# A change to a kernel

A Trainium2 kernel in raw Bass. Each change is traced through the code before it is run; then its result is given, and at the end why.

## The reference

~~~python
import numpy as np
import jax
import jax.numpy as jnp
def _softmax(x, axis=-1):
    return jax.nn.softmax(x, axis=axis)
def _gelu(x):
    return jax.nn.gelu(x, approximate=True)
def _silu(x):
    return jax.nn.silu(x)
def _sigmoid(x):
    return jax.nn.sigmoid(x)
def _layernorm(x, axis=-1, eps=1e-05):
    m = jnp.mean(x, axis=axis, keepdims=True)
    v = jnp.var(x, axis=axis, keepdims=True)
    return (x - m) / jnp.sqrt(v + eps)
def _scatter_add(tgt, idx, src, axis=0):
    return tgt.at[idx].add(src)
def _segment_sum(src, seg, n):
    return jax.ops.segment_sum(src, seg, n)
kernel_name = 'mk_rec_standalone_d1_rec_r8_705aee'
def setup_inputs(seed: int=0):
    np.random.seed(seed)
    _w = jnp.asarray
    def _rec_inputs():
        import jax
        import jax.numpy as jnp
        _rk = jax.random.key(seed)
        r_input = jax.random.randint(jax.random.fold_in(_rk, 1), (512, 200), 23, 149997, jnp.int32)
        return r_input
    r_input = _rec_inputs()
    def _L0_rec_setup():
        import jax, jax.numpy as jnp
        import numpy as np
        NTOKEN = 18750
        NINP = 64
        NHID = 2 * NINP
        NEDGE = 300000
        B, L = (64, 200)
        def gcn_conv(x, W, b, src, dst, n):
            h = x @ W
            deg = jnp.zeros((n,), h.dtype).at[dst].add(1.0) + 1.0
            dinv = jax.lax.rsqrt(deg)
            norm = dinv[src] * dinv[dst]
            agg = jax.ops.segment_sum(h[src] * norm[:, None], dst, num_segments=n)
            return agg + h * (dinv * dinv)[:, None] + b
        key = jax.random.key(seed)
        ks = jax.random.split(key, 8)
        def xavier(k, shape):
            scale = (2.0 / (shape[0] + shape[1])) ** 0.5
            return scale * jax.random.normal(k, shape, jnp.float32)
        emb = xavier(ks[0], (NTOKEN, NINP)).at[0].set(0.0)
        W1 = xavier(ks[1], (NINP, NHID))
        b1 = jnp.zeros((NHID,), jnp.float32)
        W2 = xavier(ks[2], (NHID, NINP))
        b2 = jnp.zeros((NINP,), jnp.float32)
        edge_index = jax.random.randint(ks[3], (2, NEDGE), 0, NTOKEN, dtype=jnp.int32).astype(jnp.int64)
        inp = jax.random.randint(ks[4], (B, L), 0, NTOKEN, dtype=jnp.int32).astype(jnp.int64)
        input_timestamp = jax.random.randint(ks[5], (B, L), 0, 37500, dtype=jnp.int32).astype(jnp.int64)
        return {'emb': emb, 'W1': W1, 'b1': b1, 'W2': W2, 'b2': b2, 'input': inp, 'input_timestamp': input_timestamp, 'edge_index': edge_index}
    _L0_rec_all = _L0_rec_setup()
    _L0_rec_in = {k: v for k, v in _L0_rec_all.items() if k in ('emb', 'W1', 'b1', 'W2', 'b2', 'input_timestamp', 'edge_index')}
    del _L0_rec_all
    return {'r_input': r_input, 'L0_rec_emb': _L0_rec_in['emb'], 'L0_rec_W1': _L0_rec_in['W1'], 'L0_rec_b1': _L0_rec_in['b1'], 'L0_rec_W2': _L0_rec_in['W2'], 'L0_rec_b2': _L0_rec_in['b2'], 'L0_rec_input_timestamp': _L0_rec_in['input_timestamp'], 'L0_rec_edge_index': _L0_rec_in['edge_index']}
def reference(r_input, L0_rec_emb, L0_rec_W1, L0_rec_b1, L0_rec_W2, L0_rec_b2, L0_rec_input_timestamp, L0_rec_edge_index):
    import jax
    import jax.numpy as jnp
    def _L0_rec_ref(emb, W1, b1, W2, b2, input, input_timestamp, edge_index):
        import jax, jax.numpy as jnp
        import numpy as np
        NTOKEN = 18750
        NINP = 64
        NHID = 2 * NINP
        NEDGE = 300000
        B, L = (64, 200)
        def gcn_conv(x, W, b, src, dst, n):
            h = x @ W
            deg = jnp.zeros((n,), h.dtype).at[dst].add(1.0) + 1.0
            dinv = jax.lax.rsqrt(deg)
            norm = dinv[src] * dinv[dst]
            agg = jax.ops.segment_sum(h[src] * norm[:, None], dst, num_segments=n)
            return agg + h * (dinv * dinv)[:, None] + b
        src, dst = (edge_index[0], edge_index[1])
        h = gcn_conv(emb, W1, b1, src, dst, NTOKEN)
        nodes = gcn_conv(h, W2, b2, src, dst, NTOKEN)
        b_, l_ = input.shape
        return nodes[input.reshape(-1)].reshape(b_, l_, NINP)
    y = _L0_rec_ref(L0_rec_emb, L0_rec_W1, L0_rec_b1, L0_rec_W2, L0_rec_b2, r_input, L0_rec_input_timestamp, L0_rec_edge_index)
    return y
_drawn_inputs = setup_inputs
def setup_inputs(seed=0):
    import zlib
    import numpy as np
    out = dict(_drawn_inputs(seed))
    spreads = {'L0_rec_b1': (0.0, 0.1), 'L0_rec_b2': (0.0, 0.1)}
    factors = {'L0_rec_emb': 8.0, 'L0_rec_W1': 8.0}
    for name, (base, spread) in spreads.items():
        noise = np.random.default_rng([zlib.crc32(name.encode()), seed]).standard_normal(out[name].shape)
        drawn = base * np.exp(spread * noise) if base else spread * noise
        out[name] = jnp.asarray(drawn.astype(out[name].dtype))
    for name, factor in factors.items():
        out[name] = (out[name] * factor).astype(out[name].dtype)
    return out
~~~

## The kernel

This version passes the check below. Parts that the changes do not touch are left out, as marked.

~~~python
from contextlib import ExitStack
import concourse.bass as bass
from concourse import mybir
ALU = mybir.AluOpType
ACT = mybir.ActivationFunctionType
AX = mybir.AxisListType
F32 = mybir.dt.float32
BF16 = mybir.dt.bfloat16
I32 = mybir.dt.int32
I16 = mybir.dt.int16
P = 128
NODES, F, HID, EDGES = 18750, 64, 128, 300000
BATCH, SEQ = 512, 200
# ... lines 14 to 21 stand in the diff
BLOCKS = -(-NODES // P)
BB = 8
NBATCH = 19
# ... lines 25 to 29 left out
CHUNKS, SB = 5, 16
COLS = (1 << SB) // P
ALL = CHUNKS * COLS
EP = 125
EC = EDGES // EP
CE = EC // CHUNKS
OFF = 2
KSHIFT = 15
PADKEY = float(2 ** 127)
TG = 20
HT = TG // 2
GROUPS = -(-(-(-EC * EP // CHUNKS // P)) * CHUNKS // TG)
TILES = GROUPS * TG
W = 2
HB = EC // TG
def gcn_program(nc, r_input, emb, w1, b1, w2, b2, edges, out):
    table = nc.dram_tensor("table", (PADB * P, ROW), BF16, kind="Internal").ap()
    marks = nc.dram_tensor("marks", (2 * P, P), BF16, kind="Internal").ap()
# ... lines 48 to 50 left out
    with ctx:
        def sb(name, shape, dt):
            return ctx.enter_context(nc.sbuf_tensor(name, shape, dt))
        def sem(name):
            return ctx.enter_context(nc.semaphore(name))
# ... lines 56 to 59 left out
        dlo = raw[0:EP, 2 * EC:2 * EC + EC // 2].bitcast(BF16)
        dhi = raw[0:EP, 2 * EC + EC // 2:3 * EC].bitcast(BF16)
        skey = raw[:, 0:TILES]
        sidx = sb("sidx", [P, TILES], I32)
        sdst = raw[:, EC:EC + TILES]
        rel = raw[:, 2 * EC:2 * EC + TILES // 2].bitcast(BF16)
# ... lines 66 to 72 left out
        k_a, k_b = carve(ALL), carve(ALL)
        stage, zt, tnode = carve(BB * F), carve(BB * F), carve(BB * F)
        res = carve(2 * BB * F).rearrange("p (n f) -> p n f", n=2)
        tab = carve(BB * ROW).bitcast(BF16).rearrange("p (s b f) -> p s b f", s=2, f=ROW)
        sgn_t = sb("sgn_t", [P, 7, P], BF16)
# ... lines 78 to 84 stand in the diff
        ohw = oh[:, 0, 0:W * P * HT].rearrange("p (j t) -> p j t", t=HT)
        ring = sb("ring", [P, TG, ROW], BF16)
        gidx = sb("gidx", [P, TG], I32)
        keep = sb("keep", [P, TILES], F32)
        junk = sb("junk", [P, W * P], BF16)
        valid = sb("valid", [1, TILES], F32)
        vgrp = sb("vgrp", [1, GROUPS], F32)
        ngrp = sb("ngrp", [1, 1], I32)
        mask = sb("mask", [P, 2 * P], F32)
        maskt = sb("maskt", [P, 2, P], BF16)
        rlo, rhi = (keep[:, n * (RT // 2):(n + 1) * (RT // 2)].bitcast(BF16) for n in range(2))
        blo = sb("blo", [1, TILES], I16)
        span = sb("span", [1, TILES], I16)
# ... lines 98 to 102 left out
        rowf = sb("rowf", [P, 1], F32)
        ident = sb("ident", [P, P], F32)
        sel = sb("sel", [P, 2, P], BF16)
        zero = sb("zero", [P, BLOCKS], BF16)
# ... lines 107 to 115 left out
        req = sb("req", [P, RT], I32)
        oidx = sb("oidx", [P, 2, ROUND], I32)
        reqkey = sb("reqkey", [P, RT], F32)
        top8 = sb("top8", [P, 8], F32)
        comp = sb("comp", [P, GROUPS * 8], F32)
        ccol = sb("ccol", [P, 2, RCOLS], I32)
        cnt = sb("cnt", [P, 1], F32)
# ... lines 123 to 128 stand in the diff
        xdst = sb("xdst", [P, 1], I32)
        xdsf = sb("xdsf", [P, 1], F32)
        xoh = sb("xoh", [P, P], BF16)
        psum = [ctx.enter_context(nc.psum_tensor(f"ps{i}", [P, 512], F32)) for i in range(8)]
        marks_out = sem("marks_out")
# ... lines 134 to 137 left out
        req_in = sem("req_in")
        iotas = sem("iotas")
# ... lines 140 to 145 stand in the diff
        scaled = sem("scaled")
        part_act = sem("part_act")
# ... lines 148 to 151 left out
        tr_l = sem("tr_l")
        tr_t = sem("tr_t")
        ev_l = sem("ev_l")
        ev_t = sem("ev_t")
        prep = sem("prep")
        bc = sem("bc")
        sorted_ready = sem("sorted_ready")
        idx_ready = sem("idx_ready")
        gathered = [sem(f"gathered{u}") for u in range(TG)]
        oh_ready = sem("oh_ready")
        mm_done = sem("mm_done")
# ... lines 163 to 168 left out
        setup_mm = sem("setup_mm")
# ... lines 170 to 186 left out
        got = [sem(f"got{q}") for q in range(QG)]
        put = [sem(f"put{q}") for q in range(QG)]
        block = ctx.enter_context(nc.Block())
        def batches(eng, body):
            for s in range(2):
                body(s, s, 0)
            with eng.Fori(1, NBATCH // 2) as i:
# ... lines 194 to 200 stand in the diff
        phases = range(8, SB + 1)
        steps = [("sign", 0, k_b, k_a, 0)]
# ... lines 203 to 222 left out
        TO_L, TO_T = (len(turns) + 1) // 2 * CHUNKS, len(turns) // 2 * CHUNKS
        def turn(pe, src, signal):
            for c in range(CHUNKS):
                for q in range(COLS // P):
                    mm = pe.transpose(psum[c][:, q * P:(q + 1) * P],
# ... lines 228 to 242 left out
        class Count:
# ... lines 244 to 246 left out
            def add(self):
# ... lines 248 to 251 left out
        def _(sp):
            sp.dma_start(dst_raw, edges[1].rearrange("(p j) -> p j", p=EP)).then_inc(edge_in, 16)
            sp.dma_start(src_raw, edges[0].rearrange("(p j) -> p j", p=EP)).then_inc(edge_in, 16)
            sp.dma_start(w1s[:, :], w1).then_inc(w_in, 16)
            sp.dma_start(w2s[:, :], w2).then_inc(w_in, 16)
            sp.dma_start(b1s[:, :], b1.rearrange("(h a) -> h a", a=1)).then_inc(w_in, 16)
            sp.dma_start(b2r[:, :], b2.rearrange("(a f) -> a f", a=1).to_broadcast([P, F])).then_inc(w_in, 16)
            sp.dma_start(req[:, :], r_input.rearrange("a b -> (a b)").rearrange("(p t) -> p t", p=P)).then_inc(req_in, 16)
# ... lines 260 to 267 stand in the diff
                    rows = table[bass.ds(g * (BB * P), BB * P), :].rearrange("(b p) f -> p b f", p=P)
# ... lines 269 to 276 stand in the diff
            sp.wait_ge(rows_ready, 1)
            sp.dma_start(last, acc3[(LAST % P):(LAST % P) + 1, LAST // P, :]).then_inc(last_out, 16)
            sp.wait_ge(last_out, 16)
            sp.dma_start(lrow[:, :], last.to_broadcast([P, F])).then_inc(last_in, 16)
            for n, (blk0, blk1) in enumerate(PIECES):
                sp.wait_ge(rows_ready, n + 2)
                sp.dma_start(nodes[blk0 * P:blk1 * P, :].rearrange("(b p) f -> p b f", p=P), acc3[:, blk0:blk1, :]).then_inc(nodes_out, 16)
            sp.dma_start(nodes[FULLB * P:NODES, :], acc3[0:TAIL, FULLB, :]).then_inc(nodes_out, 16)
            rows = out.rearrange("a b f -> (a b) f").rearrange("(p r t) f -> p r (t f)", p=P, t=FILL)
            sp.wait_ge(fill_ready, 1)
            sp.dma_start(rows, fill.unsqueeze(1).to_broadcast([P, RT // FILL, FILL * F])).then_inc(filled, 16)
            sp.wait_ge(filled, 16)
# ... lines 289 to 298 stand in the diff
                    x = acc[:, bass.ds(g * (BB * F), BB * F)].rearrange("p (b f) -> p b f", f=F)
                    r = [res[:, n, :].rearrange("p (b f) -> p b f", f=F) for n in range(2)]
# ... lines 301 to 304 left out
                    pool.tensor_tensor(r[1], r[0], tab[:, s, :, F:2 * F], ALU.subtract).then_inc(part_pool, 1)
                batches(pool, rest)
                pool.wait_ge(tab_out[0], 16 * (NBATCH // 2 + 1) * (layer + 1))
                pool.wait_ge(tab_out[1], 16 * (NBATCH // 2) * (layer + 1))
                if layer:
                    pool.wait_ge(sorted_ready, layer + 1)
                with pool.Fori(0, groups_of(pool, layer)) as i:
                    for u in range(TG):
                        if u % HT == 0:
                            pool.wait_ge(idx_ready, (i + layer * GROUPS) * 2 + (u // HT + 1))
                            pool.sem_inc(held, 1)
                        pool.indirect_dma_start(
                            out=ring[:, u, :], out_offset=None, in_=table,
                            in_offset=bass.IndirectOffsetOnAxis(ap=gidx[:, u:u + 1], axis=0)).then_inc(gathered[u], 16)
# ... lines 319 to 322 left out
            pool.sem_inc(round_done, 1)
            pool.wait_ge(nodes_out, 16 * (len(PIECES) + 1))
            with pool.Fori(0, rounds) as r:
                pool.wait_ge(out_idx, r + 1)
                pool.sem_inc(held, 1)
# ... lines 328 to 349 left out
        def _(act):
# ... lines 351 to 353 left out
            for layer in range(2):
                def parts(g, s, i):
# ... lines 356 to 371 left out
                def nodes_t(g):
                    act.wait_ge(node_tr, g + 1)
                    act.activation(zt[:, :], psum[5][:, :], ACT.Copy).then_inc(node_zt, 1)
# ... lines 375 to 379 left out
                for n, dst in enumerate(turned):
                    for c in range(CHUNKS):
                        act.wait_ge(tr_t, (layer * len(turned) + n) * CHUNKS + c + 1)
                        act.activation(dst[:, c * COLS:(c + 1) * COLS], psum[c][:, 0:COLS], ACT.Copy).then_inc(ev_t, 1)
                    if layer:
                        nodes_t(2 * n + 1)
                        nodes_t(2 * n + 2)
                act.wait_ge(sorted_ready, layer + 1)
                with act.Fori(0, groups_of(act, layer)) as i:
                    for h in range(2):
                        act.wait_ge(mm_done, (i + layer * GROUPS) * TG + (h + 1) * HT)
                        act.copy(gidx[:, h * HT:(h + 1) * HT],
                                 sidx[:, bass.ds(i * TG + h * HT, HT)]).then_inc(idx_ready, 1)
                    if layer == 0:
                        act.wait_ge(taken, i * 2 + 2)
                        act.copy(comp[:, bass.ds(i * 8, 8)], top8[:, :]).then_inc(comp_done, 1)
            act.wait_ge(counts, 1)
            rounds = act.value_load(nreq[0:1, 1:2], min_val=1, max_val=RCOLS // ROUND)
            with act.Fori(0, rounds) as r:
                act.wait_ge(round_done, r + 1)
                act.copy(oidx[:, :, :], ccol[:, :, bass.ds(r * ROUND, ROUND)]).then_inc(out_idx, 1)
        @block.tensor
        def _(pe):
            visits = Count(pe, "pe_visits")
            def sort_turns(rnd, between):
                for n, (ready, src) in enumerate(turns):
                    pe.wait_ge(k_stage, rnd * SORT_STEPS + ready)
                    if n % 2:
                        pe.wait_ge(ev_l, rnd * (TO_L - CHUNKS) + (n + 1) // 2 * CHUNKS)
                    elif n + rnd:
                        pe.wait_ge(ev_t, rnd * TO_T + n // 2 * CHUNKS)
                    turn(pe, src, tr_t if n % 2 else tr_l)
                    if between:
                        between(n)
            def tile_blocks(rnd):
                n = TILES // CHUNKS
                for e in range(2):
                    pe.wait_ge(prep, rnd * (1 + CHUNKS) + 1 + CHUNKS * e)
                    for c in range(CHUNKS):
                        pe.matmul(psum[c][:, 0:n], sel[:, e, :], sblk[:, c * n:(c + 1) * n],
                                  start=True, stop=True).then_inc(bc, 1)
            pe.sem_inc(mm_done, FREE_MM)
            pe.sem_inc(hist_mm, 2)
            pe.wait_ge(const, 2)
            pe.wait_ge(w_in, 64)
            pe.transpose(psum[6][:, 0:F], w1s[:, :], ident[0:F, 0:F]).then_inc(setup_mm, 1)
# ... lines 426 to 455 stand in the diff
                with pe.Fori(0, groups_of(pe, layer)) as i:
                    most = pe.value_load(gspan[0:1, bass.ds(i, 1)], min_val=0, max_val=BLOCKS)
                    with pe.If(most >= W):
                        for u in range(TG):
                            pe.wait_ge(gathered[u], (i + (layer * GROUPS + 1)) * 16)
                        pe.sem_inc(held, 1)
                        with pe.Fori(0, TG) as u:
                            s = pe.value_load(span[0:1, bass.ds(i * TG + u, 1)], min_val=0, max_val=BLOCKS)
                            with pe.If(s >= W):
                                with pe.Fori(W, s + 1) as j:
                                    visits.add()
                                    pe.wait_ge(x_oh, visits.value())
                                    for a in range(PARTS):
                                        mm = pe.matmul(psum[4][:, 0:F], xoh[:, :],
# ... lines 470 to 475 left out
                    for u in range(TG):
# ... lines 477 to 480 left out
                        for w in range(W):
                            for a in range(PARTS):
                                mm = pe.matmul(psum[u % NPS][:, w * F:(w + 1) * F],
                                               ohw[:, w * P:(w + 1) * P, u % HT], ring[:, u, a * F:(a + 1) * F],
                                               start=(a == 0), stop=(a == PARTS - 1))
                        mm.then_inc(mm_done, 1)
                if layer == 0:
                    def node_rows(g):
                        pe.wait_ge(node_st, g * 3 + 1 + 1)
                        for q in range(BB // 2):
                            mm = pe.transpose(psum[5][:, q * P:(q + 1) * P], stage[:, q * P:(q + 1) * P], ident[:, :])
                        mm.then_inc(node_tr, 1)
                        pe.wait_ge(node_zt, g + 1)
                        for q in range(BB // 2):
                            mm = pe.matmul(psum[6][:, q * P:(q + 1) * P], zt[:, q * P:(q + 1) * P], w12[:, :],
                                           start=True, stop=True)
                        mm.then_inc(node_mm, 1)
                    pe.wait_ge(counts_in, 1)
                    pe.transpose(psum[7][0:1, 0:P], cnt[:, 0:1], ident[:, :]).then_inc(count_tr, 1)
                    sort_turns(1, node_rows)
                    tile_blocks(1)
        @block.vector
        def _(dve):
            visits = Count(dve, "dve_visits")
            chain = Count(dve, "dve_chain")
            blk_reg = dve.alloc_register("dve_block")
            at = [0]
            def link(ins):
# ... lines 509 to 524 stand in the diff
            link(dve.memset(acc[:, FULLB * F:], 0.0))
            dve.sem_inc(const, 1)
# ... lines 527 to 535 stand in the diff
            link(dve.tensor_copy(sel[:, 0, :], ident[:, 0:1].to_broadcast([P, P])))
# ... lines 537 to 559 stand in the diff
            dve.tensor_scalar(b1r[:, :], zf[:, :], b1s[:, 0:1], None, ALU.add)
            link(dve.tensor_copy(w1t[:, F:2 * F], psum[6][:, 0:F]))
            dve.sem_inc(const, 1)
            dve.wait_ge(setup_mm, 3)
            dve.tensor_copy(w12[0:F, 0:F], psum[5][0:F, 0:F])
            dve.tensor_copy(w12[F:2 * F, F:2 * F], psum[5][F:2 * F, 0:F])
            link(dve.tensor_copy(c12[:, :], psum[4][:, 0:F]))
            dve.wait_ge(req_in, 16)
            reqf, reqn = k_a[:, 0:RT], k_a[:, RT:2 * RT]
            link(dve.tensor_copy(reqf, req[:, :]))
# ... lines 570 to 603 stand in the diff
            link(dve.reciprocal(dinv[:, :], nwt[:, :]))
            link(dve.tensor_tensor(nwt[:, :], dinv[:, :], dinv[:, :], ALU.mult))
            link(dve.tensor_tensor(nwt[:, :], nwt[:, :], deg[:, :], ALU.mult))
            link(dve.tensor_scalar(nwt[:, :], nwt[:, :], -0.5, 1.5, ALU.mult, ALU.add))
            link(dve.tensor_tensor(dinv[:, :], dinv[:, :], nwt[:, :], ALU.mult))
            dve.wait_ge(emb_in, 32)
            link(dve.tensor_tensor(acc3, acc3, dinv[:, :].unsqueeze(2).to_broadcast([P, PADB, F]), ALU.mult))
            dve.sem_inc(scaled, 1)
# ... lines 612 to 617 left out
            def signed(src, dst, k):
                a, b = (x.rearrange("p (g j) -> p g j", j=P) for x in (src, dst))
                dve.tensor_tensor(b, a, sgn_t[:, k:k + 1, :].to_broadcast([P, ALL // P, P]), ALU.mult).then_inc(k_stage, 1)
# ... lines 621 to 626 left out
            def node_stage(g):
                wait_if(dve, node_mm, g)
                d3 = dinv[:, g * BB:(g + 1) * BB].unsqueeze(2).to_broadcast([P, BB, F])
                dve.tensor_tensor(b3(stage), acc3[:, g * BB:(g + 1) * BB, :], d3, ALU.mult).then_inc(node_st, 1)
            def node_next(g):
                d3 = dinv[:, g * BB:(g + 1) * BB].unsqueeze(2).to_broadcast([P, BB, F])
                dve.wait_ge(node_mm, g + 1)
# ... lines 634 to 639 stand in the diff
                for what, k, src, dst, before in steps:
                    if before:
                        dve.wait_ge(k_stage, rnd * SORT_STEPS + before)
# ... lines 643 to 648 left out
                            due = None
                    else:
# ... lines 651 to 656 stand in the diff
                                dve.wait_ge(tr_l, rnd * TO_L + (k - 8) * CHUNKS + c + 1)
                                dve.tensor_tensor(dst[:, c * COLS:(c + 1) * COLS], psum[c][:, 0:COLS],
                                                  sgn_l[:, k - 8, :], ALU.mult).then_inc(ev_l, 1)
                            dve.wait_ge(ev_l, rnd * (TO_L - CHUNKS) + (k - 7) * CHUNKS)
                        else:
# ... lines 662 to 667 stand in the diff
                    link(dve.tensor_copy(skey.bitcast(F32).rearrange("p (r c) -> p r c", c=CHUNKS)[:, :, c], psum[c][:, 0:rows]))
                if nodes_too:
# ... lines 670 to 676 stand in the diff
                for c in range(CHUNKS):
                    cut = slice(c * rows, (c + 1) * rows)
                    dve.wait_ge(bc, (2 * rnd) * CHUNKS + c + 1)
                    dve.tensor_scalar(blo[0:1, cut], psum[c][0:1, 0:rows], float(-OFF), None, ALU.add)
                    dve.scalar_tensor_tensor(out=rel[:, cut], in0=psum[c][:, 0:rows], scalar=float(-P), in1=sdst[:, cut],
                                             op0=ALU.mult, op1=ALU.add).then_inc(prep, 1)
                dve.wait_ge(prep, (rnd + 1) * (1 + CHUNKS))
                for c in range(CHUNKS):
                    cut = slice(c * rows, (c + 1) * rows)
                    dve.wait_ge(bc, (2 * rnd + 1) * CHUNKS + c + 1)
                    link(dve.scalar_tensor_tensor(out=span[0:1, cut], in0=psum[c][0:1, 0:rows], scalar=float(-OFF),
                                                  in1=blo[0:1, cut], op0=ALU.add, op1=ALU.subtract))
                link(dve.tensor_reduce(gspan[0:1, :], span[0:1, :].rearrange("p (g t) -> p g t", t=TG), AX.X, ALU.max))
                link(dve.tensor_scalar(valid[:, :], skey[0:1, :].bitcast(F32), PADKEY, None, ALU.is_lt))
                link(dve.tensor_reduce(vgrp[:, :], valid[:, :].rearrange("p (g t) -> p g t", t=TG), AX.X, ALU.max))
                link(dve.tensor_reduce(vgrp[:, 0:1], vgrp[:, :], AX.X, ALU.add))
                link(dve.tensor_scalar(ngrp[:, :], vgrp[:, 0:1], 1.0, None, ALU.max))
                dve.sem_inc(sorted_ready, 1)
            sort(0, False)
# ... lines 696 to 701 stand in the diff
                    with dve.If(most >= W):
                        dve.wait_ge(added, (i + base) * TG + FREE_PS)
                        dve.sem_inc(held, 1)
                        with dve.Fori(0, TG) as u:
                            s = dve.value_load(span[0:1, bass.ds(i * TG + u, 1)], min_val=0, max_val=BLOCKS)
                            with dve.If(s >= W):
                                first = dve.value_load(blo[0:1, bass.ds(i * TG + u, 1)], min_val=0, max_val=BLOCKS - 1)
                                chain.add()
                                dve.tensor_scalar(xdst[:, :], skey[:, bass.ds(i * TG + u, 1)], KSHIFT, None,
                                                  ALU.logical_shift_right).then_inc(x_chain, 1)
# ... lines 712 to 730 left out
                    for u in range(TG):
# ... lines 732 to 743 left out
                        if layer == 0 and u == 8:
                            dve.wait_ge(taken, i * 2 + 2)
                            dve.sem_inc(held, 1)
                            dve.match_replace(reqkey[:, :], top8[:, :], reqkey[:, :], 0.0).then_inc(taken, 1)
                        first = firsts[u % HT]
                        dve.wait_ge(mm_done, (i + base) * TG + (u + 1 + FREE_MM))
                        dve.wait_ge(added, (i + base) * TG + (u + FREE_PS))
                        window = acc[:, bass.ds(first * F, W * F)]
                        dve.tensor_tensor(window, psum[u % NPS][:, 0:W * F], window, ALU.add).then_inc(added, 1)
                        if layer == 0:
                            dve.wait_ge(flagged, i * TG + (u + 1))
                            dve.scalar_tensor_tensor(
                                out=junk[:, :], in0=ohw[:, :, u % HT], scalar=1.0,
                                in1=wanted[:, bass.ds(first * P, W * P)], op0=ALU.mult, op1=ALU.mult,
                                accum_out=keep[:, bass.ds(i * TG + u, 1)]).then_inc(flagged, 1)
                if layer == 0:
                    dve.wait_ge(added, GROUPS * TG + FREE_PS)
                    dve.wait_ge(flagged, GROUPS * TG + 1)
                    dve.sem_inc(node_st, 1)
                    dve.wait_ge(comp_done, GROUPS + 1)
                    cb = comp[:, 0:RCOLS].bitcast(I32)
                    t0, t1 = k_a[:, 0:RCOLS], k_a[:, RCOLS:2 * RCOLS]
                    link(dve.tensor_scalar(ccol[:, 0, :], cb, (1 << KSHIFT) - 1, None, ALU.bitwise_and))
                    link(dve.tensor_scalar(t0.bitcast(I32), cb, KSHIFT, 1023, ALU.logical_shift_right, ALU.bitwise_and))
                    link(dve.tensor_scalar(t1, t0.bitcast(I32), -1.0, pbase[:, 0:1], ALU.mult, ALU.add))
# ... lines 769 to 772 left out
                    dve.sem_inc(counts_in, 1)
# ... lines 774 to 776 left out
                    link(dve.tensor_scalar(nrf[:, 1:1 + RCOLS // ROUND], io_r[0:1, 0:RCOLS // ROUND], float(ROUND), nrf[:, 0:1],
                                           ALU.mult, ALU.is_lt))
                    link(dve.tensor_reduce(nrf[:, 7:8], nrf[:, 1:1 + RCOLS // ROUND], AX.X, ALU.add))
                    link(dve.tensor_scalar(nreq[:, 1:2], nrf[:, 7:8], 1.0, None, ALU.max))
                    dve.sem_inc(counts, 1)
                    far = k_a[:, 0:TILES]
                    link(dve.tensor_scalar(far, rel, float(W * P), None, ALU.is_ge))
                    link(dve.tensor_tensor(keep[:, :], keep[:, :], far, ALU.max))
                    link(dve.memset(k_b, PADKEY))
                    link(dve.copy_predicated(k_b.rearrange("p (c j) -> p j c", c=CHUNKS)[:, 0:TILES // CHUNKS, :],
                                             keep[:, :].bitcast(I32).rearrange("p (j c) -> p j c", c=CHUNKS),
                                             skey.bitcast(F32).rearrange("p (j c) -> p j c", c=CHUNKS)))
                    sort(1, True)
            dve.wait_ge(added, (groups_of(dve, 1) + GROUPS) * TG + FREE_PS)
            for n, (blk0, blk1) in enumerate([(FULLB, BLOCKS)] + PIECES):
                m = blk1 - blk0
                if n == 1:
                    dve.wait_ge(last_in, 16)
                    link(dve.tensor_copy(fill.rearrange("p (t f) -> p t f", f=F), lrow[:, :].unsqueeze(1).to_broadcast([P, FILL, F])))
                    dve.sem_inc(fill_ready, 1)
                link(dve.tensor_tensor(acc3[:, blk0:blk1, :], acc3[:, blk0:blk1, :], dinv[:, blk0:blk1].unsqueeze(2).to_broadcast([P, m, F]), ALU.mult))
                link(dve.tensor_tensor(acc3[:, blk0:blk1, :], acc3[:, blk0:blk1, :], b2r[:, :].unsqueeze(1).to_broadcast([P, m, F]), ALU.add))
                dve.sem_inc(rows_ready, 1)
# ... lines 800 to 814 left out
~~~

## The check

Each version is built for the chip and then run in the instruction-level simulator with its race detector on. The run must end, and the outputs must be finite and agree with the reference within bounds. A version can fail by a data race, a semaphore race, a deadlock, NaN or inf, wrong values, a read of memory that it has not written, or a refusal by the build. The simulator fills memory that was never written with NaN and refuses most reads of bytes that still belong to an earlier tile.

## Change 1, to the kernel above

~~~diff
--- before.py
+++ after.py
@@ -14,8 +14,8 @@
 REQS = BATCH * SEQ
 RT = REQS // P
 LAST = NODES - 1
-OG = 20
-QG = 7
+OG = 10
+QG = 14
 ROUND = OG * QG
 RCOLS = -(-RT // ROUND) * ROUND
 FILL = 25
@@ -78,7 +78,6 @@
         sgn_l = sb("sgn_l", [P, SB - 7, COLS], BF16)
         io_r = sb("io_r", [P, RT], I32)
         it_i = io_r[:, 0:COLS]
-        it_x = sb("it_x", [P, P], I32)
         it_y = sb("it_y", [P, 1], I32)
         iorep = sb("iorep", [P, W * P, HT], BF16)
         oh = sb("oh", [P, 2, (P + BLOCKS) * HT], BF16)
@@ -123,6 +122,8 @@
         nreq = sb("nreq", [1, 2], I32)
         nrf = sb("nrf", [1, 8], F32)
         pbase = sb("pbase", [P, 1], F32)
+        odd = sb("odd", [P, 1], F32)
+        odd_i = sb("odd_i", [P, 1], I32)
         lrow = sb("lrow", [P, F], F32)
         fill = k_a[:, 0:FILL * F]
         xblk = sb("xblk", [P, PADB], F32)
@@ -140,6 +141,7 @@
         const = sem("const")
         hist_oh = sem("hist_oh")
         hist_mm = sem("hist_mm")
+        counted = sem("counted")
         step = sem("step")
         deg_ready = sem("deg_ready")
         root = sem("root")
@@ -194,7 +196,10 @@
                 for s in range(2):
                     body(i * 2 + s, s, i)
             body(NBATCH - 1, 0, NBATCH // 2)
-        REQ_MM = RT // HT + 1
+        TURN_HALVES = [3 if n % 2 else 2 for n in range(17)]
+        R1 = sum(TURN_HALVES)
+        R0 = RT // HT - R1
+        assert R0 % 2 == 0 and R0 > 0
         FREE_MM, FREE_PS = TG, 4
         NPS = 4
         PIECES = [(0, 37), (37, 74), (74, 110), (110, FULLB)]
@@ -260,8 +265,6 @@
             sp.wait_ge(const, 1)
             sp.dma_start(acc3[:, 0:FULLB, :], emb[0:FULLB * P, :].rearrange("(b p) f -> p b f", p=P)).then_inc(emb_in, 16)
             sp.dma_start(acc3[0:TAIL, FULLB, :], emb[FULLB * P:NODES, :]).then_inc(emb_in, 16)
-            sp.wait_ge(const, 5)
-            sp.dma_start(marks.rearrange("(n p) j -> p n j", p=P), maskt[:, :, :]).then_inc(marks_out, 16)
             for layer in range(2):
                 def store(g, s, i):
                     sp.wait_ge(part_act, PARTS * (g + 1 + layer * NBATCH))
@@ -269,8 +272,10 @@
                     sp.dma_start(rows, tab[:, s]).then_inc(tab_out[s], 16)
                 batches(sp, store)
                 if layer == 0:
+                    sp.wait_ge(const, 5)
+                    sp.dma_start(marks.rearrange("(n p) j -> p n j", p=P), maskt[:, :, :]).then_inc(marks_out, 16)
                     sp.wait_ge(marks_out, 16)
-                    sp.wait_ge(sorted_ready, 1)
+                    sp.wait_ge(tr_l, TO_L)
                     sp.wait_ge(tab_out[0], 16 * (NBATCH // 2 + 1))
                     sp.wait_ge(tab_out[1], 16 * (NBATCH // 2))
                     sp.dma_start(wanted, marks.rearrange("(a n) j -> a (n j)", a=1)[:, 0:PADB * P].to_broadcast([P, PADB * P])).then_inc(wanted_in, 16)
@@ -289,10 +294,16 @@
         @block.gpsimd
         def _(pool):
             pool.iota(io_r[:, :], pattern=[[1, RT]], base=0, channel_multiplier=0).then_inc(iotas, 1)
-            pool.iota(it_x[:, 0:P], pattern=[[1, P]], base=0, channel_multiplier=P).then_inc(iotas, 1)
             pool.iota(it_y[:, 0:1], pattern=[[1, 1]], base=0, channel_multiplier=1).then_inc(iotas, 1)
             pool.iota(iorep[:, :, :], pattern=[[1, W * P], [0, HT]], base=0, channel_multiplier=0,
                       allow_small_or_imprecise_dtypes=True).then_inc(iotas, 1)
+            for k in range(SB):
+                dst, bits, q = (sgn_t[:, k, :], 7, k) if k < 7 else (sgn_l[:, k - 7, :], SB - 7, k - 7)
+                pattern = [[0, 1 << (bits - 2 - q)], [1, 2], [1, 2]] if q < bits - 1 else [[1, 2]]
+                if q:
+                    pattern = pattern + [[0, 1 << q]]
+                pool.iota(dst, pattern=[d for d in pattern if d[1] > 1], base=0, channel_multiplier=0,
+                          allow_small_or_imprecise_dtypes=True).then_inc(iotas, 1)
             for layer in range(2):
                 def rest(g, s, i):
                     b = g + layer * NBATCH
@@ -426,30 +437,35 @@
             pe.wait_ge(const, 3)
             pe.matmul(psum[5][:, 0:F], w1t[:, :], w2s[:, :], start=True, stop=True).then_inc(setup_mm, 1)
             pe.matmul(psum[4][:, 0:F], b1r[:, :], w2s[:, :], start=True, stop=True).then_inc(setup_mm, 1)
-            pe.matmul(psum[7][:, 0:BLOCKS], sel[:, 0, :], zero[:, :], start=True, stop=False)
-            with pe.Fori(0, RT // TG) as i:
+            def count_half(bank, parts, h, n):
+                lane = oh[0:parts, h, 0:P * HT].rearrange("p (j t) -> p j t", t=HT)
+                blk = oh[0:parts, h, P * HT:].rearrange("p (j t) -> p j t", t=HT)
+                pe.wait_ge(hist_oh, n)
+                for t in range(HT):
+                    mm = pe.matmul(bank[:, 0:BLOCKS], lane[:, :, t], blk[:, :, t], start=False, stop=False)
+                mm.then_inc(hist_mm, 1)
+            def count_end(bank):
+                pe.matmul(bank[:, 0:BLOCKS], sel[:, 0, :], zero[:, :], start=False, stop=True).then_inc(counted, 1)
+            for bank in (psum[6], psum[7]):
+                pe.matmul(bank[:, 0:BLOCKS], sel[:, 0, :], zero[:, :], start=True, stop=False)
+            with pe.Fori(0, R0 // 2) as i:
                 for h in range(2):
-                    lane = oh[:, h, 0:P * HT].rearrange("p (j t) -> p j t", t=HT)
-                    blk = oh[:, h, P * HT:].rearrange("p (j t) -> p j t", t=HT)
-                    pe.wait_ge(hist_oh, i * 4 + (2 * h + 2))
-                    for t in range(HT):
-                        mm = pe.matmul(psum[7][:, 0:BLOCKS], lane[:, :, t], blk[:, :, t], start=False, stop=False)
-                    mm.then_inc(hist_mm, 1)
-            pe.matmul(psum[7][:, 0:BLOCKS], sel[:, 0, :], zero[:, :], start=False, stop=True).then_inc(hist_mm, 1)
-            pe.wait_ge(const, 4)
-            for n in range(2):
-                pe.transpose(psum[6][:, n * P:(n + 1) * P], mask[:, n * P:(n + 1) * P], ident[:, :]).then_inc(setup_mm, 1)
-            pe.matmul(psum[7][:, 0:BLOCKS], sel[:, 0, :], zero[:, :], start=True, stop=False)
+                    count_half(psum[6], P, h, i * 4 + (2 * h + 2))
             with pe.Fori(0, HB) as i:
                 for h in range(2):
-                    lane = oh[0:EP, h, 0:P * HT].rearrange("p (j t) -> p j t", t=HT)
-                    blk = oh[0:EP, h, P * HT:].rearrange("p (j t) -> p j t", t=HT)
-                    pe.wait_ge(hist_oh, i * 4 + (RT // HT * 2 + 2 * h + 2))
-                    for t in range(HT):
-                        mm = pe.matmul(psum[7][:, 0:BLOCKS], lane[:, :, t], blk[:, :, t], start=False, stop=False)
-                    mm.then_inc(hist_mm, 1)
-            pe.matmul(psum[7][:, 0:BLOCKS], sel[:, 0, :], zero[:, :], start=False, stop=True).then_inc(hist_mm, 1)
-            sort_turns(0, None)
+                    count_half(psum[7], EP, h, i * 4 + (2 * R0 + 2 * h + 2))
+            count_end(psum[7])
+            def requests(n):
+                if n < len(TURN_HALVES):
+                    for m in range(sum(TURN_HALVES[:n]), sum(TURN_HALVES[:n + 1])):
+                        count_half(psum[6], P, m % 2, 2 * (R0 + 2 * HB + m + 1))
+                    if n == len(TURN_HALVES) - 1:
+                        count_end(psum[6])
+                elif n == len(TURN_HALVES):
+                    pe.wait_ge(const, 4)
+                    for q in range(2):
+                        pe.transpose(psum[5][:, q * P:(q + 1) * P], mask[:, q * P:(q + 1) * P], ident[:, :]).then_inc(setup_mm, 1)
+            sort_turns(0, requests)
             tile_blocks(0)
             for layer in range(2):
                 pe.wait_ge(sorted_ready, layer + 1)
@@ -509,16 +525,12 @@
                 at[0] += 1
                 ins.then_inc(step, 1)
                 dve.wait_ge(step, at[0])
-            def one_hots(n, parts, lanes, blocks, base):
-                with dve.Fori(0, n) as i:
-                    for h in range(2):
-                        lane = oh[0:parts, h, 0:P * HT].rearrange("p (j t) -> p j t", t=HT)
-                        blk = oh[0:parts, h, P * HT:].rearrange("p (j t) -> p j t", t=HT)
-                        dve.wait_ge(hist_mm, i * 2 + (h + 1 + base))
-                        for o, d, m in ((lane, lanes, P), (blk, blocks, BLOCKS)):
-                            dve.tensor_tensor(o, iorep[0:parts, 0:m, :],
-                                              d[0:parts, bass.ds(i * TG + h * HT, HT)].unsqueeze(1).to_broadcast([parts, m, HT]),
-                                              ALU.is_equal).then_inc(hist_oh, 1)
+            def one_hots(parts, lanes, blocks, half, h, n):
+                dve.wait_ge(hist_mm, n)
+                for o, d, m in ((oh[0:parts, h, 0:P * HT], lanes, P), (oh[0:parts, h, P * HT:], blocks, BLOCKS)):
+                    dve.tensor_tensor(o.rearrange("p (j t) -> p j t", t=HT), iorep[0:parts, 0:m, :],
+                                      d[0:parts, bass.ds(half * HT, HT)].unsqueeze(1).to_broadcast([parts, m, HT]),
+                                      ALU.is_equal).then_inc(hist_oh, 1)
             dve.sem_inc(added, FREE_PS)
             dve.sem_inc(flagged, 1)
             dve.sem_inc(taken, 1)
@@ -527,9 +539,10 @@
             dve.memset(zero[:, :], 0.0)
             dve.memset(w12[:, :], 0.0)
             dve.memset(zf[:, :], 0.0)
+            dve.memset(mask[:, :], 0.0)
             dve.memset(deg[:, :], 1.0)
             link(dve.memset(k_b[:, :], PADKEY))
-            dve.wait_ge(iotas, 4)
+            dve.wait_ge(iotas, 3)
             dve.tensor_copy(colf[:, :], it_i[:, 0:P])
             link(dve.tensor_copy(rowf[:, :], it_y[:, 0:1]))
             link(dve.tensor_scalar(ident[:, :], colf[:, :], rowf[:, 0:1], None, ALU.is_equal))
@@ -537,23 +550,13 @@
             link(dve.tensor_copy(sel[:, 1, :], ident[:, P - 1:P].to_broadcast([P, P])))
             link(dve.tensor_scalar(xblk[:, :], it_i[:, 0:PADB], float(P), float(OFF * P), ALU.mult, ALU.add))
             dve.sem_inc(const, 1)
-            for k in range(7):
-                if k == 0:
-                    link(dve.tensor_scalar(k_a[:, 0:P].bitcast(I32), it_x[:, 0:P], 1, 1, ALU.logical_shift_right, ALU.bitwise_and))
-                else:
-                    link(dve.tensor_scalar(k_a[:, P:2 * P].bitcast(I32), it_x[:, 0:P], k, None, ALU.logical_shift_right))
-                    link(dve.tensor_scalar(k_a[:, 0:P].bitcast(I32), it_x[:, 0:P], k + 1, None, ALU.logical_shift_right))
-                    link(dve.tensor_tensor(k_a[:, P:2 * P].bitcast(I32), k_a[:, 0:P].bitcast(I32), k_a[:, P:2 * P].bitcast(I32), ALU.bitwise_xor))
-                    link(dve.tensor_scalar(k_a[:, 0:P].bitcast(I32), k_a[:, P:2 * P].bitcast(I32), 1, None, ALU.bitwise_and))
-                link(dve.tensor_scalar(sgn_t[:, k, :], k_a[:, 0:P].bitcast(I32), -2.0, 1.0, ALU.mult, ALU.add))
-            for k in range(7, SB):
-                x = k_a[:, 0:COLS].bitcast(I32)
-                y = k_a[:, COLS:2 * COLS].bitcast(I32)
-                link(dve.tensor_scalar(x, it_i, k - 7, None, ALU.logical_shift_right))
-                link(dve.tensor_scalar(y, it_i, k - 6, None, ALU.logical_shift_right))
-                link(dve.tensor_tensor(x, x, y, ALU.bitwise_xor))
-                link(dve.tensor_scalar(y, x, 1, None, ALU.bitwise_and))
-                link(dve.tensor_scalar(sgn_l[:, k - 7, :], y, -2.0, 1.0, ALU.mult, ALU.add))
+            link(dve.tensor_scalar(odd_i[:, :], it_y[:, 0:1], 1, None, ALU.bitwise_and))
+            link(dve.tensor_copy(odd[:, :], odd_i[:, :]))
+            dve.wait_ge(iotas, 3 + SB)
+            link(dve.tensor_scalar(sgn_t[:, 6, :], sgn_t[:, 6, :], odd[:, 0:1], None, ALU.add))
+            for sgn in (sgn_t, sgn_l):
+                link(dve.tensor_scalar(sgn[:, :, :], sgn[:, :, :], 1.0, -2.0, ALU.is_equal, ALU.mult))
+                link(dve.tensor_scalar(sgn[:, :, :], sgn[:, :, :], 1.0, None, ALU.add))
             dve.wait_ge(setup_mm, 1)
             dve.wait_ge(w_in, 64)
             dve.tensor_copy(w1t[:, 0:F], psum[6][:, 0:F])
@@ -570,34 +573,24 @@
             link(dve.tensor_scalar(reqn, reqf, 0.0, float(NODES), ALU.is_lt, ALU.mult))
             link(dve.tensor_tensor(reqf, reqf, reqn, ALU.add))
             link(dve.tensor_scalar(req[:, :], reqf, 0.0, float(NODES - 1), ALU.max, ALU.min))
-            a, b = k_a[:, 0:RT].bitcast(I32), k_a[:, RT:2 * RT].bitcast(I32)
-            link(dve.tensor_scalar(a, io_r[:, :], -1.0, float(RT - 1 + (1 << 15)), ALU.mult, ALU.add))
-            link(dve.tensor_scalar(b, a, KSHIFT, None, ALU.logical_shift_left))
-            link(dve.tensor_tensor(a, b, req[:, :], ALU.bitwise_or))
-            link(dve.tensor_scalar(k_a[:, RT:2 * RT], req[:, :], float(LAST), None, ALU.is_lt))
-            link(dve.tensor_tensor(reqkey[:, :], k_a[:, 0:RT], k_a[:, RT:2 * RT], ALU.mult))
-            link(dve.tensor_scalar(pbase[:, :], rowf[:, :], float(RT), float(RT - 1), ALU.mult, ALU.add))
             low = k_a[:, 0:RT].bitcast(I32)
             link(dve.tensor_scalar(low, req[:, :], P - 1, None, ALU.bitwise_and))
             link(dve.tensor_copy(rlo, low))
             link(dve.tensor_scalar(low, req[:, :], 7, None, ALU.logical_shift_right))
             link(dve.tensor_copy(rhi, low))
-            one_hots(RT // TG, P, rlo, rhi, 0)
-            link(dve.memset(mask[:, :], 0.0))
-            dve.wait_ge(hist_mm, REQ_MM + 2)
-            link(dve.tensor_scalar(mask[:, 0:BLOCKS], psum[7][:, 0:BLOCKS], 1.0, None, ALU.min))
-            dve.sem_inc(const, 1)
+            with dve.Fori(0, R0 // 2) as i:
+                for h in range(2):
+                    one_hots(P, rlo, rhi, i * 2 + h, h, i * 2 + (h + 1))
             dve.wait_ge(edge_in, 32)
             low = k_a[0:EP, 0:EC].bitcast(I32)
             link(dve.tensor_scalar(low, dst_raw, P - 1, None, ALU.bitwise_and))
             link(dve.tensor_copy(dlo, low))
             link(dve.tensor_scalar(low, dst_raw, 7, None, ALU.logical_shift_right))
             link(dve.tensor_copy(dhi, low))
-            one_hots(HB, EP, dlo, dhi, REQ_MM)
-            dve.wait_ge(setup_mm, 5)
-            link(dve.tensor_copy(maskt[:, :, :].rearrange("p n j -> p (n j)"), psum[6][:, 0:2 * P]))
-            dve.sem_inc(const, 1)
-            dve.wait_ge(hist_mm, REQ_MM + 2 + 2 * HB + 1)
+            with dve.Fori(0, HB) as i:
+                for h in range(2):
+                    one_hots(EP, dlo, dhi, i * 2 + h, h, i * 2 + (h + 1 + R0))
+            dve.wait_ge(counted, 1)
             link(dve.tensor_scalar(deg[:, 0:BLOCKS], psum[7][:, 0:BLOCKS], 1.0, None, ALU.add))
             dve.sem_inc(deg_ready, 1)
             dve.wait_ge(root, 1)
@@ -634,6 +627,14 @@
                 dve.tensor_tensor(b3(tnode), b3(psum[6][:, :]), c12[:, :].unsqueeze(1).to_broadcast([P, BB, F]), ALU.add).then_inc(node_st, 1)
                 dve.wait_ge(node_st, g * 3 + 3)
                 dve.tensor_tensor(acc3[:, g * BB:(g + 1) * BB, :], b3(tnode), d3, ALU.mult).then_inc(node_st, 1)
+            def requests(n):
+                if n < len(TURN_HALVES):
+                    for m in range(sum(TURN_HALVES[:n]), sum(TURN_HALVES[:n + 1])):
+                        one_hots(P, rlo, rhi, R0 + m, m % 2, R0 + 2 * HB + m + 1)
+                else:
+                    dve.wait_ge(counted, 2)
+                    link(dve.tensor_scalar(mask[:, 0:BLOCKS], psum[6][:, 0:BLOCKS], 1.0, None, ALU.min))
+                    dve.sem_inc(const, 1)
             def sort(rnd, nodes_too):
                 n = 0
                 due = None
@@ -651,6 +652,8 @@
                         if nodes_too:
                             node_stage(n)
                             due = n
+                        else:
+                            requests(n)
                         n += 1
                         if what == "from_l":
                             for c in range(CHUNKS):
@@ -662,6 +665,10 @@
                             dve.wait_ge(ev_t, rnd * TO_T + (k - 7) * CHUNKS)
                 if nodes_too:
                     node_stage(n)
+                else:
+                    dve.wait_ge(setup_mm, 5)
+                    link(dve.tensor_copy(maskt[:, :, :].rearrange("p n j -> p (n j)"), psum[5][:, 0:2 * P]))
+                    dve.sem_inc(const, 1)
                 rows = TILES // CHUNKS
                 for c in range(CHUNKS):
                     dve.wait_ge(tr_l, rnd * TO_L + len(phases) * CHUNKS + c + 1)
@@ -670,7 +677,7 @@
                     node_next(n)
                 link(dve.tensor_scalar(sidx[:, :], skey, (1 << KSHIFT) - 1, None, ALU.bitwise_and))
                 link(dve.tensor_scalar(sdst, skey, KSHIFT, None, ALU.logical_shift_right))
-                tmp = k_a[:, 0:TILES].bitcast(I32)
+                tmp = keep[:, :].bitcast(I32)
                 link(dve.tensor_scalar(tmp, skey, KSHIFT + 7, None, ALU.logical_shift_right))
                 link(dve.tensor_scalar(sblk, tmp, float(BLOCKS - 1 + OFF), None, ALU.min))
                 dve.sem_inc(prep, 1)
@@ -696,6 +703,13 @@
             for layer in range(2):
                 base = layer * GROUPS
                 if layer == 0:
+                    a, b = sdst[:, 0:RT], sdst[:, RT:2 * RT]
+                    link(dve.tensor_scalar(a, io_r[:, :], -1.0, float(RT - 1 + (1 << 15)), ALU.mult, ALU.add))
+                    link(dve.tensor_scalar(b, a, KSHIFT, None, ALU.logical_shift_left))
+                    link(dve.tensor_tensor(a, b, req[:, :], ALU.bitwise_or))
+                    link(dve.tensor_scalar(b.bitcast(F32), req[:, :], float(LAST), None, ALU.is_lt))
+                    link(dve.tensor_tensor(reqkey[:, :], a.bitcast(F32), b.bitcast(F32), ALU.mult))
+                    link(dve.tensor_scalar(pbase[:, :], rowf[:, :], float(RT), float(RT - 1), ALU.mult, ALU.add))
                     dve.wait_ge(wanted_in, 16)
                 with dve.Fori(0, groups_of(dve, layer)) as i:
                     most = dve.value_load(gspan[0:1, bass.ds(i, 1)], min_val=0, max_val=BLOCKS)
~~~

### Trace

1. Hunks in order.
- Constants: `OG` 20→10 and `QG` 7→14.
- Buffers: `it_x` goes; `odd` and `odd_i` come in, [P,1] each. Semaphore `counted` is new.
- `TURN_HALVES`, `R1` and `R0` replace `REQ_MM`.
- SP: the `marks` store moves after the layer-0 table stores, and the `wanted` load waits on `tr_l` instead of `sorted_ready`.
- Pool: 16 iotas fill `sgn_t` and `sgn_l`.
- PE: the request histogram goes to psum[6], partly between sort turns. Edges stay in psum[7], and mask transposes go to psum[5].
- DVE: `one_hots` handles one half; `mask` is cleared early; the sign tables are finished by four instructions; `reqkey` is built after sort 0 in `sdst`; `tmp` moves to `keep`; `requests(n)` runs inside the sort.

2. Constants. RT = 102400/128 = 800. ROUND = 10·14 = 140, as 20·7 was, so RCOLS stays 840. Semaphores grow by 14 for `got`/`put` and 1 for `counted`. The printed names stay below the 256 on the core, of which some are reserved, though the full list is not printed. The bodies that use OG and QG are left out.

3. Halves. TURN_HALVES has nine 2s and eight 3s: R1 = 42, R0 = 80−42 = 38, even. HB = 2400/20 = 120. Slot parity: request m follows 38+240 halves, so `m % 2` continues the alternation.

4. Does `hist_mm` protect each `oh` slot? It starts at 2. Global half g waits for g+1, meaning g−1 halves are consumed, so half g−2 has been read.
- First: g=0 waits 1.
- Edge start: g=38 waits `0+1+38`.
- Last edge: i=119, h=1 waits 277 = 238+1+38.
- Requests: m=0 waits 279; m=41 waits 320 = 319+1.
- PE waits `hist_oh` 2(g+1): 2 at g=0, 78 at g=38, 640 at the end. All agree.

5. Could the interleaving deadlock? The phases are 8..16. The final read is `tr_l ... len(phases)*CHUNKS`, so there are 19 turns, n=0..18, and TO_L=50. DVE calls `requests(n)` before consuming turn n; PE calls it after issuing turn n. At n=1 DVE prepares m=2,3,4, and m=4 needs half 2 consumed. PE reaches that after turn 1, whose keys and `ev_l` count 5 come from earlier DVE steps. At n=16 PE issues `count_end(psum[6])`. At n=17 DVE waits `counted` 2 and raises `const` to 4; PE waits `const` 4 and makes `setup_mm` 5, which DVE needs only after the loop. No cycle among the printed lines.

6. PSUM. The start matmul on psum[6] follows `pe.wait_ge(const, 3)`, which DVE raises after its linked psum[6] copy. All four quadrants and 147 columns are cleared once, and later matmuls use `start=False`. Turns write psum[0..4] only, so no other start clears bank 6. psum[5] was copied into `w12` before `const` 4. `counted` reaches 1 by the edge count and 2 by the request count, in PE order.

7. SP. `marks` waits for `const` 5 after the stores; DVE raises it in sort 0 without needing anything that SP issues after that wait. Whether `wanted` shares the carved area is in left-out lines. `tr_l` at 50 means the last turn has read its keys, and the tail no longer writes `k_a`: `tmp` and `reqkey` moved off it. `rlo`/`rhi` in `keep` are last read at n=16, before `tmp` lands there.

8. `reqkey`. TILES = 118·20 = 2360, so `sdst[:, 0:RT]` and `sdst[:, RT:2 * RT]` fit in 1600 words. The last printed read of `sdst` in sort 0 is the `rel` computation, and `prep` is waited before the tail ends. Sort 1 rewrites it. The links order the chain.

9. Sign tables: shape. For q<bits−1 the count is 2^(bits−2−q)·4·2^q = 2^bits, giving 128 for `sgn_t` and 512 for `sgn_l`. DVE waits `3 + SB` = 19, matching 3+16 increments. At most four dims, the layout the Trainium skill's SBUF page gives for an operand. Values 0,1,2 are exact in bf16. `is_equal` 1 then ·(−2), then +1, gives −1 exactly where the sum is 1.

10. Sign tables: content, against the removed code.
- k=1: old bit1 xor bit2. New pattern `[0,16],[1,2],[1,2],[0,2]` sums bits 1 and 2. Same.
- k=6: old bit6 xor bit7, with bit7 = p&1 since `channel_multiplier=P`. New is bit6 + `odd`. Same.
- k=7: old bit0 xor bit1 of the column. New q=0 gives the same.
- k=15: old bit8 xor bit9, the latter 0. New `[[1,2]]` plus `[0,256]` is bit8. Same.
- k=0: old `it_x, 1, 1, logical_shift_right, bitwise_and` is bit1 alone. New q=0 pattern is `[[0,32],[1,2],[1,2]]`, that is bit0 + bit1, so the sign follows bit0 xor bit1. At j=0,1,2,3 the old signs are +,+,−,−; the new ones are +,−,−,+.

11. Is k=0 corrected later? The only fix-up before the fold is on `sgn_t[:, 6, :]`. The first step is `("sign", 0, k_b, k_a, 0)`, and `signed` multiplies by `sgn_t[:, k:k + 1, :]`. The tables are differences between successive direction signs, so the product telescopes from an absolute first sign of bit1. The new first sign carries an extra factor −1 on every odd j. Compare steps permute keys but restore no sign, so a key that began at an odd column ends negated.

12. Consequence. About half the edge keys come out negative and sort before the positive ones, together with pads at −2^127. `logical_shift_right` by KSHIFT+7 on a set sign bit gives a huge block, clamped by `min` to BLOCKS−1+OFF. `rel` is then far outside the two-block window, so these edges match no node. Negative pads also push valid keys past the 472 rows kept per chunk. `sidx` keeps only the low 15 bits, so the negated keys still name their own source rows. A tile where negative keys turn to positive may give a negative `span` and meet the `min_val=0` of a `value_load`; that is possible only if its group takes the wide path. The sums stay finite, but aggregation loses many edges.

13. Weighing. The semaphores, banks and moved buffers close on the printed lines. The k=0 sign table is wrong on every schedule and corrupts sort 0. A bounds stop at the span load ranks below it. The forecast is finite but wrong outputs.

Verdict before the run: it gives wrong values (chance of passing: 5 in 100).

### Result

The version gave wrong values.

~~~text
output 0 (512, 200, 64): relative error 3.419e-01 (under 2e-2 is asked for); farthest at (133, 14, 23): 0.06253768503665924 for 0.5004135966300964
~~~

## Trying a fix

Steps 10 and 11 found this fault: `sgn_t[:, 0, :]` holds bit0 xor bit1, not bit1. The 3.419e-01 error, with 0.0625 for 0.5004 at (133, 14, 23), fits lost edges. The `pattern` line must drop bit0 at `k == 0` only.

~~~diff
--- before.py
+++ after.py
@@ -300,5 +300,5 @@
             for k in range(SB):
                 dst, bits, q = (sgn_t[:, k, :], 7, k) if k < 7 else (sgn_l[:, k - 7, :], SB - 7, k - 7)
-                pattern = [[0, 1 << (bits - 2 - q)], [1, 2], [1, 2]] if q < bits - 1 else [[1, 2]]
+                pattern = [[0, 1 << (bits - 2 - q)], [1, 2], [1 if k else 0, 2]] if q < bits - 1 else [[1, 2]]
                 if q:
                     pattern = pattern + [[0, 1 << q]]
~~~

At k=0 the pattern becomes `[[0, 32], [1, 2], [0, 2]]`: 128 elements reading 0,0,1,1, which the two closing instructions turn into +,+,−,−, the old table. At k=7 `k` is nonzero, so its two-bit sum stays. Instruction counts, semaphore counts and space are unchanged. The remaining risk is a second numeric fault in left-out lines that use `OG` or `QG`, or in the moved request histogram; the printed waits and banks agree, so a pass is expected. Chance of passing: 92 in 100.

The patched version passed the check.

The pass confirms that the k = 0 table was the only fault the check met. The patch cures it and adds no instruction or wait; it gives up nothing of the change. The DVE could instead have written `sgn_t[:, 0, :]` from `it_i` with the removed shift and mask, at the cost of extra instructions. The patched version was not run on a chip, and the pass does not show how the error was split.

## Why change 1 failed

The deciding rule is arithmetic in the code: each later sign table is a difference of neighbouring index bits, but the first is an absolute sign and needs bit 1 alone. Before the change, the separate `if k == 0:` branch on the DVE took that one bit. The rule belongs to the sort itself, so a chip running the failing version would lose the same edges, and this is no checker objection.

The trace in hindsight. The forecast was right. Steps 10 and 11 decided it and hold.

Step 1 is false in "finished by four instructions": five finish the tables, one add on `sgn_t[:, 6, :]` and two for each of `sgn_t` and `sgn_l`. Step 4 is false in "i=119, h=1 waits 277 = 238+1+38": `i * 2 + (h + 1 + R0)` is 238+2+38 = 278, which is g+1 for g=277, so its conclusion that the slots are protected stands.

The result shows no stop at the span load, which step 12 left as possible. The failing run ended with finite outputs, so no deadlock was met, as step 5 forecast. The patched version passed with the moved histogram, banks and buffers in place. Step 7 rested on left-out lines for where `wanted` lies, and step 2 for the bodies using `OG` and `QG`. The key building that step 12 relies on is also left out.

To carry over. When generated patterns replace computed tables in a loop, compare each index with the removed code, above all a first entry that had its own branch.
